# A change to a kernel

A Trainium2 kernel in Tile for eight cores. Each change is traced through the code before it is run; then its result is given, and at the end why.

## The inputs

From the reference program:

~~~python
kernel_name = 'mk_adaln_ffn_d2_seqx_r4_bd82c9'
~~~

The reference program's inputs, by name, type and shape, before any split over the cores:

~~~text
x: bfloat16 [64, 64, 1024]
cond_128: bfloat16 [64, 128]
fside_S_0: bfloat16 [64]
L0_cond_weight: bfloat16 [64, 16, 9]
L0_cond_c_weight: bfloat16 [64, 128]
L0_ffn_W_base: bfloat16 [1024, 1024]
L0_ffn_b_base: bfloat16 [1024]
L0_ffn_W_router: bfloat16 [8, 1024]
L0_ffn_lora_A: bfloat16 [8, 16, 1024]
L0_ffn_lora_B: bfloat16 [8, 1024, 16]
L1_cond_W0: bfloat16 [128, 128]
L1_cond_b0: bfloat16 [128]
L1_cond_W1: bfloat16 [128, 128]
L1_cond_b1: bfloat16 [128]
L1_cond_W2: bfloat16 [128, 8]
L1_cond_b2: bfloat16 [8]
L1_cond_weight: bfloat16 [8, 64, 64, 1]
L1_cond_bias_k: bfloat16 [8, 64]
L1_ffn_W_base: bfloat16 [1024, 1024]
L1_ffn_b_base: bfloat16 [1024]
L1_ffn_W_gate: bfloat16 [8, 1024]
L1_ffn_W_thr: bfloat16 [1024]
L1_ffn_b_thr: bfloat16 [1]
L1_ffn_A_w: bfloat16 [8, 16, 1024]
L1_ffn_B_w: bfloat16 [8, 1024, 16]
~~~

## The kernel

This version passes the check below.

~~~python
from concourse import mybir
import concourse.bass as bass
from contextlib import ExitStack
from concourse.libnrt import PhysicalAddress, get_dma_mask_from_physical, logical_to_physical_core_id
BF = mybir.dt.bfloat16
F32 = mybir.dt.float32
ALU = mybir.AluOpType
ACTF = mybir.ActivationFunctionType
AX = mybir.AxisListType
ALL = ("core_a", "core_b", "hbm")
P = 128
NS = 8
C = 64
L = 1024
KB = 8
XW = 1032
PA = 652
PB = 640
GO = 140
BIG = 3.0e38
CHUNKS = [(q, h * 512, 512) for q in range(3) for h in range(2)] + [(3, 0, 512), (3, 512, 256), (3, 768, 256)]
def input_shard_spec():
    return {
        "x": (ALL, None, None),
        "cond_128": (ALL, None),
        "L0_ffn_W_base": (None, ALL),
        "L0_ffn_W_router": (None, ALL),
        "L0_ffn_lora_A": (None, None, ALL),
        "L0_ffn_lora_B": (None, ALL, None),
        "L1_ffn_W_base": (None, ALL),
        "L1_ffn_W_gate": (None, ALL),
        "L1_ffn_W_thr": (ALL,),
        "L1_ffn_A_w": (None, None, ALL),
        "L1_ffn_B_w": (None, ALL, None),
    }
def kernel(tc, ins, outs):
    nc = tc.nc
    out = outs[0]
    groups = [list(range(8))]
    x = ins["x"]
    with (
        tc.sbuf_pool(name="const", bufs=1) as cp,
        tc.sbuf_pool(name="small", bufs=4) as sp,
        tc.psum_pool(name="pc", bufs=2) as pc,
        tc.psum_pool(name="pm", bufs=4) as pm,
        tc.psum_pool(name="ph", bufs=1) as ph,
        tc.psum_pool(name="pt", bufs=1) as pt,
        ExitStack() as stack,
    ):
        wta = [cp.tile([P, KB, PA], BF, name=f"wta{i}") for i in range(2)]
        wtb = [cp.tile([P, KB, PB], BF, name=f"wtb{i}") for i in range(2)]
        land = [cp.tile([P, 8, n], BF, name=f"land{i}") for i, (_, _, n) in enumerate(CHUNKS)]
        nch = len(CHUNKS)
        cc = stack.enter_context(tc.collective(
            replica_groups=groups, shared_outs=[*(t[:] for t in wta + wtb + land)], sems=nch + 4,
        ))
        order = stack.enter_context(tc.manual_schedule())
        gmask = cp.tile([C, 4], BF, name="gmask")
        nc.gpsimd.memset(gmask[:], 1.0)
        nc.gpsimd.affine_select(
            out=gmask[:], in_=gmask[:], compare_op=ALU.is_ge, fill=0.0, base=0,
            pattern=[[-16, 4]], channel_multiplier=1,
        )
        nc.gpsimd.affine_select(
            out=gmask[:], in_=gmask[:], compare_op=ALU.is_ge, fill=0.0, base=15,
            pattern=[[16, 4]], channel_multiplier=-1,
        )
        ident = cp.tile([P, P], BF, name="ident")
        nc.gpsimd.memset(ident[:], 1.0)
        nc.gpsimd.affine_select(
            out=ident[:], in_=ident[:], compare_op=ALU.is_equal, fill=0.0, base=0,
            pattern=[[-1, P]], channel_multiplier=1,
        )
        xt = [cp.tile([P, n, XW], BF, name=f"xx{i}") for i, n in enumerate((2, 2, 4))]
        xs = [(xt[0], 0), (xt[0], 1), (xt[1], 0), (xt[1], 1), (xt[2], 0), (xt[2], 1), (xt[2], 2), (xt[2], 3)]
        for t in xt:
            nc.vector.memset(t[:, :, 0:4], 0.0)
            nc.vector.memset(t[:, :, 1026:XW], 0.0)
        def load_x(eng, i, up):
            s = (slice(0, 2), slice(2, 4), slice(4, 8))[i]
            lo, o = (C, 3) if up else (0, 4)
            eng.dma_start(out=xt[i][lo:lo + C, :, o:o + L], in_=x[s].rearrange("n c l -> c n l"))
        cwn = cp.tile([C, 16, 9], BF, name="cwn")
        wn = [cp.tile([P, 8, P], BF, name=f"wn{i}") for i in range(2)]
        an = [cp.tile([P, P], BF, name=f"an{i}") for i in range(2)]
        bn = [cp.tile([P, 8, 16], BF, name=f"bn{i}") for i in range(2)]
        rn = [cp.tile([8 + i, P], BF, name=f"rn{i}") for i in range(2)]
        condn = cp.tile([NS, P], BF, name="condn")
        ccwn = cp.tile([C, P], BF, name="ccwn")
        fsb = cp.tile([P, C], BF, name="fsb")
        wc0 = cp.tile([P, P], BF, name="wc0")
        wc1 = cp.tile([P, P], BF, name="wc1")
        wc2 = cp.tile([P, 8], BF, name="wc2")
        bc0 = cp.tile([P, 1], BF, name="bc0")
        bc1 = cp.tile([P, 1], BF, name="bc1")
        b2b = cp.tile([P, 8], BF, name="b2b")
        wk = cp.tile([P, 4, C], BF, name="wk")
        bk = cp.tile([8, C], BF, name="bk")
        bth = cp.tile([P, 1], BF, name="bth")
        bb = [cp.tile([P, L], BF, name=f"bb{i}") for i in range(2)]
        nc.sync.dma_start(out=cwn[:], in_=ins["L0_cond_weight"][:, :, :])
        load_x(nc.scalar, 0, True)
        load_x(nc.sync, 0, False)
        nc.scalar.dma_start(out=wn[0][:], in_=ins["L0_ffn_W_base"].rearrange("(p b) d -> p b d", b=8))
        nc.sync.dma_start(out=an[0][:], in_=ins["L0_ffn_lora_A"].rearrange("e r d -> (e r) d"))
        nc.scalar.dma_start(out=rn[0][:], in_=ins["L0_ffn_W_router"][:, :])
        load_x(nc.sync, 1, False)
        load_x(nc.scalar, 1, True)
        load_x(nc.sync, 2, False)
        load_x(nc.scalar, 2, True)
        nc.gpsimd.dma_start(out=condn[:], in_=ins["cond_128"][:, :])
        nc.gpsimd.dma_start(out=ccwn[:], in_=ins["L0_cond_c_weight"][:, :])
        nc.gpsimd.dma_start(out=fsb[:], in_=ins["fside_S_0"][:].partition_broadcast(P))
        nc.gpsimd.dma_start(out=bn[0][:], in_=ins["L0_ffn_lora_B"].rearrange("e o r -> o e r"))
        nc.sync.dma_start(out=wc0[:], in_=ins["L1_cond_W0"][:, :])
        nc.sync.dma_start(out=bc0[:], in_=ins["L1_cond_b0"][:].rearrange("(p a) -> p a", a=1))
        nc.sync.dma_start(out=wc1[:], in_=ins["L1_cond_W1"][:, :])
        nc.sync.dma_start(out=bc1[:], in_=ins["L1_cond_b1"][:].rearrange("(p a) -> p a", a=1))
        nc.sync.dma_start(out=wc2[:], in_=ins["L1_cond_W2"][:, :])
        nc.sync.dma_start(out=b2b[:], in_=ins["L1_cond_b2"][:].partition_broadcast(P))
        pay = [cp.tile([P, PA + PB], BF, name=f"pay{i}") for i in range(2)]
        for i in range(2):
            nc.vector.memset(pay[i][:, P + 8 + i:GO], 0.0)
        def shard_transpose(i):
            tw = pm.tile([P, 8, P], BF, name="mm")
            for b in range(8):
                nc.tensor.transpose(tw[:, b, :], wn[i][:, b, :], ident[:])
            nr = 8 + i
            ta = pt.tile([P, P + 16], BF, name="t")
            nc.tensor.transpose(ta[:, 0:P], an[i][:], ident[:])
            nc.tensor.transpose(ta[:, P:P + nr], rn[i][:], ident[0:nr, 0:nr])
            d0 = pay[i][:, GO:PA].rearrange("d (p b) -> d b p", b=8)
            nc.scalar.copy(d0, tw[:, :, 0:64])
            nc.vector.tensor_copy(pay[i][:, 0:P + nr], ta[:, 0:P + nr])
            d1 = pay[i][:, PA:PA + 512].rearrange("d (p b) -> d b p", b=8)
            nc.vector.tensor_copy(d1, tw[:, :, 64:128])
        def shard_b(i):
            tb = pt.tile([P, P], BF, name="t")
            nc.tensor.transpose(tb[:], bn[i][:].rearrange("o e r -> o (e r)"), ident[:])
            nc.vector.tensor_copy(pay[i][:, PA + 512:PA + PB], tb[:])
        def gather(i, part):
            dst = (wta, wtb)[part][i]
            src = pay[i][:, 0:PA] if part == 0 else pay[i][:, PA:PA + PB]
            sem = cc.sems[nch + 2 * i + part]
            inc = cc.remote_dma_broadcast_einops(dst[:], src, remote_sem=sem, repeat="R p f -> S p R f")
            cc.wait_inc(sem, inc, acquire=[dst[:]])
        wrep = cp.tile([C, 10, 4, 16], BF, name="wrep")
        nc.vector.memset(wrep[:, 9], 0.0)
        nc.vector.tensor_tensor(
            wrep[:, 0:9], cwn[:].rearrange("c i k -> c k i").unsqueeze(2).to_broadcast([C, 9, 4, 16]),
            gmask[:].unsqueeze(1).unsqueeze(3).to_broadcast([C, 9, 4, 16]), op=ALU.mult,
        )
        tcw = pt.tile([P, 5, C], BF, name="t")
        for m in range(5):
            nc.tensor.transpose(
                tcw[:, m, :], wrep[:, 2 * m:2 * m + 2].rearrange("c k g i -> c (k g i)"), ident[0:C, 0:C]
            )
        cw = cp.tile([P, 5, C], BF, name="cw")
        nc.vector.tensor_copy(cw[:], tcw[:])
        y0 = [cp.tile([P, KB, P], BF, name=f"y0_{q}") for q in range(4)]
        sbc = cp.tile([P, NS * C], F32, name="sbc")
        def conv(q, hb):
            pcv = pm.tile([P, 4, P], F32, name="mm")
            for b in range(4):
                kb = hb * 4 + b
                for s in range(2):
                    t, j = xs[2 * q + s]
                    for m in range(5):
                        o = kb * P + 2 * m
                        nc.tensor.matmul(
                            pcv[:, b, s * C:(s + 1) * C], lhsT=t[:, j, o:o + P], rhs=cw[:, m, :],
                            start=(m == 0), stop=(m == 4),
                        )
            return pcv
        def conv_out(q, hb, pcv):
            nc.vector.tensor_tensor(
                y0[q][:, hb * 4:hb * 4 + 4, :], pcv[:],
                sbc[:, q * P:(q + 1) * P].unsqueeze(1).to_broadcast([P, 4, P]), op=ALU.add,
            )
        c00 = conv(0, 0)
        tct = pt.tile([P, 80], BF, name="t")
        nc.tensor.transpose(tct[:, 0:8], condn[:], ident[0:8, 0:8])
        nc.tensor.transpose(tct[:, 8:72], ccwn[:], ident[0:C, 0:C])
        ct = cp.tile([P, 72], BF, name="ct")
        nc.vector.tensor_copy(ct[:], tct[:, 0:72])
        condT, ccwT = ct[:, 0:8], ct[:, 8:72]
        shard_transpose(0)
        c01 = conv(0, 1)
        ps = ph.tile([P, NS, C], F32, name="h")
        for n in range(NS):
            nc.tensor.matmul(ps[:, n, :], lhsT=ct[:, n:n + 1].to_broadcast([P, P]), rhs=ccwT, start=True, stop=True)
        nc.vector.tensor_tensor(
            sbc[:].rearrange("p (n c) -> p n c", c=C), ps[:], fsb[:].unsqueeze(1).to_broadcast([P, NS, C]), op=ALU.add
        )
        conv_out(0, 0, c00)
        conv_out(0, 1, c01)
        gather(0, 0)
        c10 = conv(1, 0)
        shard_b(0)
        gather(0, 1)
        nc.gpsimd.dma_start(out=bb[0][:], in_=ins["L0_ffn_b_base"][:].partition_broadcast(P))
        nc.gpsimd.dma_start(out=wn[1][:], in_=ins["L1_ffn_W_base"].rearrange("(p b) d -> p b d", b=8))
        nc.gpsimd.dma_start(out=an[1][:], in_=ins["L1_ffn_A_w"].rearrange("e r d -> (e r) d"))
        nc.gpsimd.dma_start(out=rn[1][0:8, :], in_=ins["L1_ffn_W_gate"][:, :])
        nc.gpsimd.dma_start(out=rn[1][8:9, :], in_=ins["L1_ffn_W_thr"][:].rearrange("(a c) -> a c", a=1))
        nc.gpsimd.dma_start(out=bn[1][:], in_=ins["L1_ffn_B_w"].rearrange("e o r -> o e r"))
        nc.gpsimd.dma_start(out=bb[1][:], in_=ins["L1_ffn_b_base"][:].partition_broadcast(P))
        nc.sync.dma_start(
            out=wk[:], in_=ins["L1_cond_weight"].rearrange("(a k) o i z -> (k o) a (i z)", k=2)
        )
        nc.sync.dma_start(out=bk[:], in_=ins["L1_cond_bias_k"][:, :])
        nc.sync.dma_start(out=bth[:], in_=ins["L1_ffn_b_thr"][:].partition_broadcast(P))
        conv_out(1, 0, c10)
        c11 = conv(1, 1)
        conv_out(1, 1, c11)
        p1 = ph.tile([P, 8], F32, name="h")
        nc.tensor.matmul(p1[:], lhsT=wc0[:], rhs=condT, start=True, stop=True)
        h1 = cp.tile([P, 8], BF, name="h1")
        nc.scalar.activation(h1[:], p1[:], ACTF.Gelu, bias=bc0[:])
        c20 = conv(2, 0)
        conv_out(2, 0, c20)
        p2 = ph.tile([P, 8], F32, name="h")
        nc.tensor.matmul(p2[:], lhsT=wc1[:], rhs=h1[:], start=True, stop=True)
        h2 = cp.tile([P, 8], BF, name="h2")
        nc.scalar.activation(h2[:], p2[:], ACTF.Gelu, bias=bc1[:])
        c21 = conv(2, 1)
        conv_out(2, 1, c21)
        p3 = ph.tile([P, 8, 8], F32, name="h")
        for n in range(NS):
            nc.tensor.matmul(p3[:, n, :], lhsT=h2[:, n:n + 1].to_broadcast([P, P]), rhs=wc2[:], start=True, stop=True)
        lg = cp.tile([P, 8, 8], F32, name="lg")
        nc.vector.tensor_tensor(lg[:], p3[:], b2b[:].unsqueeze(1).to_broadcast([P, 8, 8]), op=ALU.add)
        lmx = cp.tile([P, 8], F32, name="lmx")
        nc.vector.reduce_max(lmx[:], lg[:], axis=AX.X)
        nc.vector.tensor_tensor(lg[:], lg[:], lmx[:].unsqueeze(2).to_broadcast([P, 8, 8]), op=ALU.subtract)
        nc.scalar.activation(lg[:], lg[:], ACTF.Exp)
        c30 = conv(3, 0)
        conv_out(3, 0, c30)
        lsm = cp.tile([P, 8], F32, name="lsm")
        nc.vector.reduce_sum(lsm[:], lg[:], axis=AX.X)
        nc.vector.reciprocal(lsm[:], lsm[:])
        att = cp.tile([P, 8, 8], F32, name="att")
        nc.vector.tensor_tensor(att[:], lg[:], lsm[:].unsqueeze(2).to_broadcast([P, 8, 8]), op=ALU.mult)
        attb = cp.tile([P, 64], BF, name="attb")
        nc.vector.tensor_copy(attb[:], att[:].rearrange("p n k -> p (n k)"))
        attP = cp.tile([P, 4, 8], F32, name="attP")
        av = att[:].rearrange("p (q s) k -> p q s k", s=2)
        nc.vector.tensor_copy(attP[0:C], av[0:C, :, 0, :])
        nc.vector.tensor_copy(attP[C:P], av[C:P, :, 1, :])
        nbth = cp.tile([P, 1], F32, name="nbth")
        nc.vector.tensor_scalar(nbth[:], bth[:], -1.0, None, op0=ALU.mult)
        c31 = conv(3, 1)
        conv_out(3, 1, c31)
        xb = cp.tile([P, 4, L], BF, name="xb")
        def residual(eng, q):
            for s, o in ((0, 4), (1, 3)):
                t, j = xs[2 * q + s]
                r = slice(s * C, (s + 1) * C)
                eng.tensor_tensor(xb[r, q, :], t[r, j, o:o + L], bb[0][r, :], op=ALU.add)
        aggb = cp.tile([P, NS * C], F32, name="aggb")
        attT = cp.tile([8, NS, P], BF, name="attT")
        def aggb_1():
            tat = pt.tile([8, NS, P], BF, name="t")
            for n in range(NS):
                nc.tensor.transpose(tat[:, n, :], attb[:, 8 * n:8 * n + 8], ident[:])
            nc.scalar.copy(attT[:], tat[:])
        def aggb_2():
            pab = pc.tile([P, NS * C], F32, name="cv")
            for n in range(NS):
                nc.tensor.matmul(pab[:, n * C:(n + 1) * C], lhsT=attT[:, n, :], rhs=bk[:], start=True, stop=True)
            nc.scalar.copy(aggb[:], pab[:])
        wkd = cp.tile([P, 4, 2, C], BF, name="wkd")
        wkT = cp.tile([P, 8, C], BF, name="wkT")
        prod = cp.tile([P, 4, C, 8], F32, name="prod")
        aggw = cp.tile([P, 4, C], F32, name="aggw")
        aggd = cp.tile([P, 4, 2, C], BF, name="aggd")
        def aggw_1():
            nc.vector.tensor_copy(wkd[:], wk[:].unsqueeze(2).to_broadcast([P, 4, 2, C]))
            twk = pt.tile([P, 4, 2, C], BF, name="t")
            for a in range(4):
                nc.tensor.transpose(
                    twk[:, a].rearrange("p k o -> p (k o)"), wkd[:, a].rearrange("p d i -> p (d i)"), ident[:]
                )
            nc.scalar.copy(wkT[:], twk[:].rearrange("p a k o -> p (a k) o"))
        def aggw_2():
            for q in range(4):
                nc.gpsimd.tensor_tensor(
                    prod[:, q], wkT[:].rearrange("p k o -> p o k"),
                    attP[:, q].unsqueeze(1).to_broadcast([P, C, 8]), op=ALU.mult,
                )
        def aggw_3():
            nc.vector.memset(aggd[:], 0.0)
            nc.vector.reduce_sum(aggw[:], prod[:], axis=AX.X)
            nc.vector.tensor_copy(aggd[0:C, :, 0, :], aggw[0:C])
            nc.vector.tensor_copy(aggd[C:P, :, 1, :], aggw[C:P])
        def lora_gate(layer, yt):
            nr = 8 + layer
            hp = ph.tile([P, P + 16], F32, name="h")
            for kb in range(KB):
                nc.tensor.matmul(
                    hp[:, 0:P + nr], lhsT=yt[:, kb, :], rhs=wta[layer][:, kb, 0:P + nr],
                    start=(kb == 0), stop=(kb == KB - 1),
                )
            lt = sp.tile([P, 16], F32, name="lt")
            nc.vector.tensor_copy(lt[:, 0:nr], hp[:, P:P + nr])
            nmx = sp.tile([P, 1], F32, name="nmx")
            ex = sp.tile([P, 8], F32, name="ex")
            w = sp.tile([P, 8], F32, name="w")
            ws = sp.tile([P, 1], F32, name="ws")
            if layer == 0:
                m8 = sp.tile([P, 8], F32, name="m8")
                nc.vector.max(m8[:], lt[:, 0:8])
                nc.vector.tensor_scalar(nmx[:], m8[:, 0:1], -1.0, None, op0=ALU.mult)
                nc.scalar.activation(ex[:], lt[:, 0:8], ACTF.Exp, bias=nmx[:])
                nc.vector.memset(m8[:, 2:8], BIG)
                mr = sp.tile([P, 8], F32, name="mr")
                nc.vector.match_replace(mr[:], m8[:], lt[:, 0:8], BIG)
                nc.vector.scalar_tensor_tensor(
                    w[:], mr[:], BIG, ex[:], op0=ALU.is_ge, op1=ALU.mult, accum_out=ws[:]
                )
            else:
                es = sp.tile([P, 1], F32, name="es")
                ez = sp.tile([P, 1], F32, name="ez")
                nc.vector.reduce_max(nmx[:], lt[:, 0:8], axis=AX.X, negate=True)
                nc.scalar.activation(ez[:], lt[:, 8:9], ACTF.Exp, bias=nbth[:], scale=-1.0)
                nc.scalar.activation(ex[:], lt[:, 0:8], ACTF.Exp, bias=nmx[:], accum_out=es[:])
                nc.vector.tensor_scalar(ez[:], ez[:], 1.0, None, op0=ALU.add)
                nc.vector.reciprocal(ez[:], ez[:])
                nc.vector.tensor_scalar(ez[:], ez[:], es[:], 0.125, op0=ALU.mult, op1=ALU.mult)
                nc.vector.tensor_scalar(w[:], ex[:], ez[:], 0.0, op0=ALU.subtract, op1=ALU.max)
                nc.vector.reduce_sum(ws[:], w[:], axis=AX.X)
                nc.vector.scalar_tensor_tensor(ws[:], ws[:], 0.0, ws[:], op0=ALU.is_equal, op1=ALU.add)
            rs = sp.tile([P, 1], F32, name="rs")
            nc.vector.reciprocal(rs[:], ws[:])
            nc.vector.tensor_scalar(w[:], w[:], rs[:], 2.0, op0=ALU.mult, op1=ALU.mult)
            hw = sp.tile([P, 8, 16], BF, name="hw")
            nc.vector.tensor_tensor(
                hw[:], hp[:, 0:P].rearrange("p (e r) -> p e r", r=16),
                w[:].unsqueeze(2).to_broadcast([P, 8, 16]), op=ALU.mult,
            )
            return hw
        def ffn(layer, yt, pieces, extra=()):
            hw = lora_gate(layer, yt)
            extra = list(extra)
            accs = []
            hT = None
            def base(acc, c0, n, kb):
                w = wta[layer][:, kb, GO + c0:GO + c0 + n] if c0 < 512 else wtb[layer][:, kb, c0 - 512:c0 - 512 + n]
                nc.tensor.matmul(acc[:, 0:n], lhsT=yt[:, kb, :], rhs=w, start=(kb == 0), stop=False)
            def finish(acc, c0, n, evict):
                nc.tensor.matmul(
                    acc[:, 0:n], lhsT=hT[:], rhs=wtb[layer][:, c0 // P:(c0 + n) // P, 512:PB], start=False, stop=True
                )
                evict(acc[:, 0:n], c0, n)
            for i, (c0, n, evict) in enumerate(pieces):
                acc = pm.tile([P, 512], F32, name="mm")
                for kb in range(KB):
                    base(acc, c0, n, kb)
                    if i == 1 and kb == 2:
                        ht = pt.tile([P, P], BF, name="t")
                        nc.tensor.transpose(ht[:], hw[:].rearrange("p e r -> p (e r)"), ident[:])
                        hT = sp.tile([P, P], BF, name="hT")
                        nc.scalar.copy(hT[:], ht[:])
                    if i == 1 and kb == 5:
                        finish(*accs[0])
                if i == 0:
                    accs.append((acc, c0, n, evict))
                else:
                    finish(acc, c0, n, evict)
                if extra:
                    extra.pop(0)()
            for e in extra:
                e()
        x1 = [cp.tile([P, L], BF, name=f"x1_{q}") for q in range(4)]
        x1b = [cp.tile([P, L], BF, name=f"x1b_{q}") for q in range(4)]
        def layer0(q, extra=()):
            def evict(acc, c0, n):
                nc.vector.tensor_tensor(x1[q][:, c0:c0 + n], acc, xb[:, q, c0:c0 + n], op=ALU.add)
            ffn(0, y0[q], [(0, 512, evict), (512, 512, evict)], extra)
            nc.gpsimd.tensor_tensor(x1b[q][:], x1[q][:], bb[1][:], op=ALU.add)
        def mix(q):
            for hb in range(2):
                pcv = pc.tile([P, 4, P], F32, name="cv")
                for b in range(4):
                    kb = hb * 4 + b
                    nc.tensor.matmul(
                        pcv[:, b, :], lhsT=x1[q][:, kb * P:(kb + 1) * P],
                        rhs=aggd[:, q].rearrange("p d o -> p (d o)"), start=True, stop=True,
                    )
                nc.vector.tensor_tensor(
                    y0[q][:, hb * 4:hb * 4 + 4, :], pcv[:],
                    aggb[:, q * P:(q + 1) * P].unsqueeze(1).to_broadcast([P, 4, P]), op=ALU.add,
                )
        def layer1(q):
            pieces = []
            for i, (cq, c0, n) in enumerate(CHUNKS):
                if cq == q:
                    def evict(acc, c0, n, i=i):
                        nc.vector.tensor_tensor(land[i][:, 0, :], acc, x1b[q][:, c0:c0 + n], op=ALU.add)
                    pieces.append((c0, n, evict))
            ffn(1, y0[q], pieces)
        residual(nc.vector, 0)
        layer0(0, [lambda: (aggb_1(), residual(nc.vector, 1)), lambda: (aggw_1(), aggw_2())])
        shard_transpose(1)
        layer0(1, [lambda: (aggb_2(), shard_b(1)), lambda: aggw_3()])
        gather(1, 0)
        gather(1, 1)
        residual(nc.gpsimd, 2)
        mix(0)
        layer0(2)
        residual(nc.vector, 3)
        mix(1)
        layer1(0)
        layer0(3)
        mix(2)
        layer1(1)
        mix(3)
        layer1(2)
        layer1(3)
        outv = out.rearrange("(R q s) c l -> q (s c) R l", q=4, s=2)
        def phys(rank, arm):
            chip = arm.logical - arm.logical % 8
            return logical_to_physical_core_id(chip + rank, arm.node_id_4, trn_type="TRN2")
        for arm in tc.SwitchCoreId([mybir.EngineType.Pool, mybir.EngineType.SP], n=256):
            me = arm.logical % 8
            root = phys(0, arm)
            if me == 0:
                cc.wait_entry_barrier(synchronizes=[land[0][:]])
                total = sum(get_dma_mask_from_physical(phys(r, arm), root).bit_count() for r in range(1, 8))
                for i, (q, c0, n) in enumerate(CHUNKS):
                    cc.wait_inc(cc.sems[i], total, acquire=[land[i][:]])
                    nc.sync.dma_start(out=outv[q, :, :, c0:c0 + n], in_=land[i][:])
            else:
                to = PhysicalAddress.from_phys(root, node_id=arm.node_id_4)
                mask = get_dma_mask_from_physical(phys(me, arm), root)
                for i in range(nch):
                    cc.remote_dma(
                        land[i][:, me, :], land[i][:, 0, :], remote_sem=cc.sems[i],
                        pid=to.pnc, routing_id=to.rid, dma_engine_mask=mask,
                    )
~~~

## The check

Each version is built for the chip and then run in the instruction-level simulator with its race detector on. The run must end, and the outputs must be finite and agree with the reference within bounds. A version can fail by a data race, a semaphore race, a deadlock, NaN or inf, wrong values, a read of memory that it has not written, or a refusal by the build. The simulator fills memory that was never written with NaN and refuses most reads of bytes that still belong to an earlier tile. Tile gives a tile its slot at its first write; tiles of one tag take their slots in the order in which the code first writes them, while other ready work may be reordered; a deadlock over slots is found when the kernel is built.

## Change 1, to the kernel above

~~~diff
--- before.py
+++ after.py
@@ -41,9 +41,8 @@
     with (
         tc.sbuf_pool(name="const", bufs=1) as cp,
         tc.sbuf_pool(name="small", bufs=4) as sp,
-        tc.psum_pool(name="pc", bufs=2) as pc,
-        tc.psum_pool(name="pm", bufs=4) as pm,
-        tc.psum_pool(name="ph", bufs=1) as ph,
+        tc.psum_pool(name="pm", bufs=5) as pm,
+        tc.psum_pool(name="ph", bufs=2) as ph,
         tc.psum_pool(name="pt", bufs=1) as pt,
         ExitStack() as stack,
     ):
@@ -55,6 +54,15 @@
             replica_groups=groups, shared_outs=[*(t[:] for t in wta + wtb + land)], sems=nch + 4,
         ))
         order = stack.enter_context(tc.manual_schedule())
+        zero = cp.tile([P, 512], BF, name="zero")
+        nc.vector.memset(zero[:], 0.0)
+        junk = cp.tile([P, 1], F32, name="junk")
+        nc.scalar.activation(junk[:], zero[:, 0:1], ACTF.Gelu)
+        def warm(n):
+            pw = ph.tile([P, 512], F32, name="h")
+            for _ in range(n):
+                nc.tensor.matmul(pw[:], lhsT=zero[:, 0:P], rhs=zero[:], start=True, stop=True)
+        warm(6)
         gmask = cp.tile([C, 4], BF, name="gmask")
         nc.gpsimd.memset(gmask[:], 1.0)
         nc.gpsimd.affine_select(
@@ -71,6 +79,17 @@
             out=ident[:], in_=ident[:], compare_op=ALU.is_equal, fill=0.0, base=0,
             pattern=[[-1, P]], channel_multiplier=1,
         )
+        kmask = cp.tile([P, 8], BF, name="kmask")
+        def build_kmask():
+            nc.gpsimd.memset(kmask[:], 1.0)
+            nc.gpsimd.affine_select(
+                out=kmask[:], in_=kmask[:], compare_op=ALU.is_ge, fill=0.0, base=0,
+                pattern=[[-8, 8]], channel_multiplier=1,
+            )
+            nc.gpsimd.affine_select(
+                out=kmask[:], in_=kmask[:], compare_op=ALU.is_ge, fill=0.0, base=7,
+                pattern=[[8, 8]], channel_multiplier=-1,
+            )
         xt = [cp.tile([P, n, XW], BF, name=f"xx{i}") for i, n in enumerate((2, 2, 4))]
         xs = [(xt[0], 0), (xt[0], 1), (xt[1], 0), (xt[1], 1), (xt[2], 0), (xt[2], 1), (xt[2], 2), (xt[2], 3)]
         for t in xt:
@@ -95,7 +114,8 @@
         bc1 = cp.tile([P, 1], BF, name="bc1")
         b2b = cp.tile([P, 8], BF, name="b2b")
         wk = cp.tile([P, 4, C], BF, name="wk")
-        bk = cp.tile([8, C], BF, name="bk")
+        bk = cp.tile([P, C], BF, name="bk")
+        nc.vector.memset(bk[:], 0.0)
         bth = cp.tile([P, 1], BF, name="bth")
         bb = [cp.tile([P, L], BF, name=f"bb{i}") for i in range(2)]
         nc.sync.dma_start(out=cwn[:], in_=ins["L0_cond_weight"][:, :, :])
@@ -112,12 +132,18 @@
         nc.gpsimd.dma_start(out=ccwn[:], in_=ins["L0_cond_c_weight"][:, :])
         nc.gpsimd.dma_start(out=fsb[:], in_=ins["fside_S_0"][:].partition_broadcast(P))
         nc.gpsimd.dma_start(out=bn[0][:], in_=ins["L0_ffn_lora_B"].rearrange("e o r -> o e r"))
+        build_kmask()
         nc.sync.dma_start(out=wc0[:], in_=ins["L1_cond_W0"][:, :])
+        nc.sync.dma_start(
+            out=wk[:], in_=ins["L1_cond_weight"].rearrange("(a k) o i z -> (k o) a (i z)", k=2)
+        )
         nc.sync.dma_start(out=bc0[:], in_=ins["L1_cond_b0"][:].rearrange("(p a) -> p a", a=1))
         nc.sync.dma_start(out=wc1[:], in_=ins["L1_cond_W1"][:, :])
         nc.sync.dma_start(out=bc1[:], in_=ins["L1_cond_b1"][:].rearrange("(p a) -> p a", a=1))
         nc.sync.dma_start(out=wc2[:], in_=ins["L1_cond_W2"][:, :])
         nc.sync.dma_start(out=b2b[:], in_=ins["L1_cond_b2"][:].partition_broadcast(P))
+        nc.sync.dma_start(out=bk[0:8, :], in_=ins["L1_cond_bias_k"][:, :])
+        nc.sync.dma_start(out=bth[:], in_=ins["L1_ffn_b_thr"][:].partition_broadcast(P))
         pay = [cp.tile([P, PA + PB], BF, name=f"pay{i}") for i in range(2)]
         for i in range(2):
             nc.vector.memset(pay[i][:, P + 8 + i:GO], 0.0)
@@ -177,14 +203,16 @@
                 y0[q][:, hb * 4:hb * 4 + 4, :], pcv[:],
                 sbc[:, q * P:(q + 1) * P].unsqueeze(1).to_broadcast([P, 4, P]), op=ALU.add,
             )
+        warm(2)
         c00 = conv(0, 0)
+        shard_transpose(0)
         tct = pt.tile([P, 80], BF, name="t")
         nc.tensor.transpose(tct[:, 0:8], condn[:], ident[0:8, 0:8])
         nc.tensor.transpose(tct[:, 8:72], ccwn[:], ident[0:C, 0:C])
         ct = cp.tile([P, 72], BF, name="ct")
         nc.vector.tensor_copy(ct[:], tct[:, 0:72])
         condT, ccwT = ct[:, 0:8], ct[:, 8:72]
-        shard_transpose(0)
+        gather(0, 0)
         c01 = conv(0, 1)
         ps = ph.tile([P, NS, C], F32, name="h")
         for n in range(NS):
@@ -192,24 +220,18 @@
         nc.vector.tensor_tensor(
             sbc[:].rearrange("p (n c) -> p n c", c=C), ps[:], fsb[:].unsqueeze(1).to_broadcast([P, NS, C]), op=ALU.add
         )
+        shard_b(0)
         conv_out(0, 0, c00)
         conv_out(0, 1, c01)
-        gather(0, 0)
-        c10 = conv(1, 0)
-        shard_b(0)
-        gather(0, 1)
-        nc.gpsimd.dma_start(out=bb[0][:], in_=ins["L0_ffn_b_base"][:].partition_broadcast(P))
         nc.gpsimd.dma_start(out=wn[1][:], in_=ins["L1_ffn_W_base"].rearrange("(p b) d -> p b d", b=8))
         nc.gpsimd.dma_start(out=an[1][:], in_=ins["L1_ffn_A_w"].rearrange("e r d -> (e r) d"))
         nc.gpsimd.dma_start(out=rn[1][0:8, :], in_=ins["L1_ffn_W_gate"][:, :])
         nc.gpsimd.dma_start(out=rn[1][8:9, :], in_=ins["L1_ffn_W_thr"][:].rearrange("(a c) -> a c", a=1))
+        gather(0, 1)
+        nc.gpsimd.dma_start(out=bb[0][:], in_=ins["L0_ffn_b_base"][:].partition_broadcast(P))
         nc.gpsimd.dma_start(out=bn[1][:], in_=ins["L1_ffn_B_w"].rearrange("e o r -> o e r"))
         nc.gpsimd.dma_start(out=bb[1][:], in_=ins["L1_ffn_b_base"][:].partition_broadcast(P))
-        nc.sync.dma_start(
-            out=wk[:], in_=ins["L1_cond_weight"].rearrange("(a k) o i z -> (k o) a (i z)", k=2)
-        )
-        nc.sync.dma_start(out=bk[:], in_=ins["L1_cond_bias_k"][:, :])
-        nc.sync.dma_start(out=bth[:], in_=ins["L1_ffn_b_thr"][:].partition_broadcast(P))
+        c10 = conv(1, 0)
         conv_out(1, 0, c10)
         c11 = conv(1, 1)
         conv_out(1, 1, c11)
@@ -234,6 +256,9 @@
         nc.vector.reduce_max(lmx[:], lg[:], axis=AX.X)
         nc.vector.tensor_tensor(lg[:], lg[:], lmx[:].unsqueeze(2).to_broadcast([P, 8, 8]), op=ALU.subtract)
         nc.scalar.activation(lg[:], lg[:], ACTF.Exp)
+        wkd = cp.tile([P, 4, 2, C], BF, name="wkd")
+        wkT = cp.tile([P, 8, C], BF, name="wkT")
+        nc.vector.tensor_copy(wkd[:], wk[:].unsqueeze(2).to_broadcast([P, 4, 2, C]))
         c30 = conv(3, 0)
         conv_out(3, 0, c30)
         lsm = cp.tile([P, 8], F32, name="lsm")
@@ -241,14 +266,29 @@
         nc.vector.reciprocal(lsm[:], lsm[:])
         att = cp.tile([P, 8, 8], F32, name="att")
         nc.vector.tensor_tensor(att[:], lg[:], lsm[:].unsqueeze(2).to_broadcast([P, 8, 8]), op=ALU.mult)
-        attb = cp.tile([P, 64], BF, name="attb")
-        nc.vector.tensor_copy(attb[:], att[:].rearrange("p n k -> p (n k)"))
+        attb = cp.tile([P, P], BF, name="attb")
+        nc.vector.memset(attb[:, C:P], 0.0)
+        nc.vector.tensor_copy(attb[:, 0:C], att[:].rearrange("p n k -> p (n k)"))
         attP = cp.tile([P, 4, 8], F32, name="attP")
         av = att[:].rearrange("p (q s) k -> p q s k", s=2)
         nc.vector.tensor_copy(attP[0:C], av[0:C, :, 0, :])
         nc.vector.tensor_copy(attP[C:P], av[C:P, :, 1, :])
         nbth = cp.tile([P, 1], F32, name="nbth")
         nc.vector.tensor_scalar(nbth[:], bth[:], -1.0, None, op0=ALU.mult)
+        twk = pt.tile([P, 4, 2, C], BF, name="t")
+        for a in range(4):
+            nc.tensor.transpose(
+                twk[:, a].rearrange("p k o -> p (k o)"), wkd[:, a].rearrange("p d i -> p (d i)"), ident[:]
+            )
+        nc.scalar.copy(wkT[:], twk[:].rearrange("p a k o -> p (a k) o"))
+        krep = cp.tile([P, 16, 8], BF, name="krep")
+        nc.gpsimd.tensor_copy(krep[:], ident[:, 0:8].unsqueeze(1).to_broadcast([P, 16, 8]))
+        pbk = ph.tile([P, C], F32, name="h")
+        nc.tensor.matmul(
+            pbk[:], lhsT=krep[:].rearrange("p n k -> p (n k)"), rhs=bk[:], start=True, stop=True
+        )
+        bkn = cp.tile([P, C], BF, name="bkn")
+        nc.scalar.copy(bkn[:], pbk[:])
         c31 = conv(3, 1)
         conv_out(3, 1, c31)
         xb = cp.tile([P, 4, L], BF, name="xb")
@@ -258,41 +298,28 @@
                 r = slice(s * C, (s + 1) * C)
                 eng.tensor_tensor(xb[r, q, :], t[r, j, o:o + L], bb[0][r, :], op=ALU.add)
         aggb = cp.tile([P, NS * C], F32, name="aggb")
-        attT = cp.tile([8, NS, P], BF, name="attT")
+        attT = cp.tile([P, P], BF, name="attT")
+        bkd = cp.tile([P, NS, C], BF, name="bkd")
         def aggb_1():
-            tat = pt.tile([8, NS, P], BF, name="t")
-            for n in range(NS):
-                nc.tensor.transpose(tat[:, n, :], attb[:, 8 * n:8 * n + 8], ident[:])
+            tat = pt.tile([P, P], BF, name="t")
+            nc.tensor.transpose(tat[:], attb[:], ident[:])
             nc.scalar.copy(attT[:], tat[:])
         def aggb_2():
-            pab = pc.tile([P, NS * C], F32, name="cv")
-            for n in range(NS):
-                nc.tensor.matmul(pab[:, n * C:(n + 1) * C], lhsT=attT[:, n, :], rhs=bk[:], start=True, stop=True)
+            pab = pm.tile([P, NS * C], F32, name="mm")
+            nc.tensor.matmul(pab[:], lhsT=attT[:], rhs=bkd[:].rearrange("p n o -> p (n o)"), start=True, stop=True)
             nc.scalar.copy(aggb[:], pab[:])
-        wkd = cp.tile([P, 4, 2, C], BF, name="wkd")
-        wkT = cp.tile([P, 8, C], BF, name="wkT")
         prod = cp.tile([P, 4, C, 8], F32, name="prod")
         aggw = cp.tile([P, 4, C], F32, name="aggw")
         aggd = cp.tile([P, 4, 2, C], BF, name="aggd")
-        def aggw_1():
-            nc.vector.tensor_copy(wkd[:], wk[:].unsqueeze(2).to_broadcast([P, 4, 2, C]))
-            twk = pt.tile([P, 4, 2, C], BF, name="t")
-            for a in range(4):
-                nc.tensor.transpose(
-                    twk[:, a].rearrange("p k o -> p (k o)"), wkd[:, a].rearrange("p d i -> p (d i)"), ident[:]
-                )
-            nc.scalar.copy(wkT[:], twk[:].rearrange("p a k o -> p (a k) o"))
-        def aggw_2():
-            for q in range(4):
-                nc.gpsimd.tensor_tensor(
-                    prod[:, q], wkT[:].rearrange("p k o -> p o k"),
-                    attP[:, q].unsqueeze(1).to_broadcast([P, C, 8]), op=ALU.mult,
-                )
-        def aggw_3():
-            nc.vector.memset(aggd[:], 0.0)
-            nc.vector.reduce_sum(aggw[:], prod[:], axis=AX.X)
-            nc.vector.tensor_copy(aggd[0:C, :, 0, :], aggw[0:C])
-            nc.vector.tensor_copy(aggd[C:P, :, 1, :], aggw[C:P])
+        def agg_prod(eng, q):
+            eng.tensor_tensor(
+                prod[:, q], wkT[:].rearrange("p k o -> p o k"),
+                attP[:, q].unsqueeze(1).to_broadcast([P, C, 8]), op=ALU.mult,
+            )
+        def agg_sum(q):
+            nc.vector.reduce_sum(aggw[:, q], prod[:, q], axis=AX.X)
+            nc.vector.tensor_copy(aggd[0:C, q, 0, :], aggw[0:C, q])
+            nc.vector.tensor_copy(aggd[C:P, q, 1, :], aggw[C:P, q])
         def lora_gate(layer, yt):
             nr = 8 + layer
             hp = ph.tile([P, P + 16], F32, name="h")
@@ -339,48 +366,48 @@
                 w[:].unsqueeze(2).to_broadcast([P, 8, 16]), op=ALU.mult,
             )
             return hw
-        def ffn(layer, yt, pieces, extra=()):
-            hw = lora_gate(layer, yt)
-            extra = list(extra)
-            accs = []
-            hT = None
-            def base(acc, c0, n, kb):
-                w = wta[layer][:, kb, GO + c0:GO + c0 + n] if c0 < 512 else wtb[layer][:, kb, c0 - 512:c0 - 512 + n]
-                nc.tensor.matmul(acc[:, 0:n], lhsT=yt[:, kb, :], rhs=w, start=(kb == 0), stop=False)
-            def finish(acc, c0, n, evict):
-                nc.tensor.matmul(
-                    acc[:, 0:n], lhsT=hT[:], rhs=wtb[layer][:, c0 // P:(c0 + n) // P, 512:PB], start=False, stop=True
-                )
-                evict(acc[:, 0:n], c0, n)
-            for i, (c0, n, evict) in enumerate(pieces):
-                acc = pm.tile([P, 512], F32, name="mm")
-                for kb in range(KB):
-                    base(acc, c0, n, kb)
-                    if i == 1 and kb == 2:
-                        ht = pt.tile([P, P], BF, name="t")
-                        nc.tensor.transpose(ht[:], hw[:].rearrange("p e r -> p (e r)"), ident[:])
-                        hT = sp.tile([P, P], BF, name="hT")
-                        nc.scalar.copy(hT[:], ht[:])
-                    if i == 1 and kb == 5:
-                        finish(*accs[0])
-                if i == 0:
-                    accs.append((acc, c0, n, evict))
-                else:
-                    finish(acc, c0, n, evict)
-                if extra:
-                    extra.pop(0)()
-            for e in extra:
-                e()
+        class Ffn:
+            def __init__(self, layer, yt, pieces):
+                self.layer, self.yt, self.pieces = layer, yt, pieces
+                self.accs = {}
+            def gate(self):
+                self.hw = lora_gate(self.layer, self.yt)
+            def base(self, i, lo=0, hi=KB):
+                c0, n, _ = self.pieces[i]
+                if lo == 0:
+                    self.accs[i] = pm.tile([P, 512], F32, name="mm")
+                wa, wb = wta[self.layer], wtb[self.layer]
+                for kb in range(lo, hi):
+                    w = wa[:, kb, GO + c0:GO + c0 + n] if c0 < 512 else wb[:, kb, c0 - 512:c0 - 512 + n]
+                    nc.tensor.matmul(self.accs[i][:, 0:n], lhsT=self.yt[:, kb, :], rhs=w, start=(kb == 0), stop=False)
+            def turn(self):
+                ht = pt.tile([P, P], BF, name="t")
+                nc.tensor.transpose(ht[:], self.hw[:].rearrange("p e r -> p (e r)"), ident[:])
+                self.hT = sp.tile([P, P], BF, name="hT")
+                nc.scalar.copy(self.hT[:], ht[:])
+            def finish(self, i):
+                c0, n, evict = self.pieces[i]
+                acc = self.accs[i][:, 0:n]
+                b = wtb[self.layer][:, c0 // P:(c0 + n) // P, 512:PB]
+                nc.tensor.matmul(acc, lhsT=self.hT[:], rhs=b, start=False, stop=True)
+                evict(acc, c0, n)
+            def tail(self):
+                self.base(1, 0, 4)
+                self.turn()
+                self.base(1, 4, 8)
+                self.finish(0)
+                self.finish(1)
         x1 = [cp.tile([P, L], BF, name=f"x1_{q}") for q in range(4)]
         x1b = [cp.tile([P, L], BF, name=f"x1b_{q}") for q in range(4)]
-        def layer0(q, extra=()):
+        def layer0(q):
             def evict(acc, c0, n):
                 nc.vector.tensor_tensor(x1[q][:, c0:c0 + n], acc, xb[:, q, c0:c0 + n], op=ALU.add)
-            ffn(0, y0[q], [(0, 512, evict), (512, 512, evict)], extra)
-            nc.gpsimd.tensor_tensor(x1b[q][:], x1[q][:], bb[1][:], op=ALU.add)
+            return Ffn(0, y0[q], [(0, 512, evict), (512, 512, evict)])
+        def add_b1(eng, q):
+            eng.tensor_tensor(x1b[q][:], x1[q][:], bb[1][:], op=ALU.add)
         def mix(q):
             for hb in range(2):
-                pcv = pc.tile([P, 4, P], F32, name="cv")
+                pcv = pm.tile([P, 4, P], F32, name="mm")
                 for b in range(4):
                     kb = hb * 4 + b
                     nc.tensor.matmul(
@@ -398,25 +425,81 @@
                     def evict(acc, c0, n, i=i):
                         nc.vector.tensor_tensor(land[i][:, 0, :], acc, x1b[q][:, c0:c0 + n], op=ALU.add)
                     pieces.append((c0, n, evict))
-            ffn(1, y0[q], pieces)
+            return Ffn(1, y0[q], pieces)
+        f0 = [layer0(q) for q in range(4)]
+        f1 = [layer1(q) for q in range(4)]
+        nc.vector.memset(aggd[:], 0.0)
+        nc.gpsimd.tensor_tensor(
+            bkd[:], bkn[:].unsqueeze(1).to_broadcast([P, NS, C]),
+            kmask[:].unsqueeze(2).to_broadcast([P, NS, C]), op=ALU.mult,
+        )
+        f0[0].gate()
+        aggb_1()
+        agg_prod(nc.vector, 0)
+        agg_sum(0)
         residual(nc.vector, 0)
-        layer0(0, [lambda: (aggb_1(), residual(nc.vector, 1)), lambda: (aggw_1(), aggw_2())])
+        f0[0].base(0)
+        aggb_2()
         shard_transpose(1)
-        layer0(1, [lambda: (aggb_2(), shard_b(1)), lambda: aggw_3()])
+        f0[1].gate()
         gather(1, 0)
+        shard_b(1)
         gather(1, 1)
+        for q in (1, 2, 3):
+            agg_prod(nc.gpsimd, q)
         residual(nc.gpsimd, 2)
+        f0[0].tail()
+        add_b1(nc.gpsimd, 0)
+        residual(nc.vector, 1)
+        f0[1].base(0)
         mix(0)
-        layer0(2)
+        f0[1].base(1)
+        f0[1].turn()
+        f1[0].gate()
+        f0[1].finish(0)
+        f0[1].finish(1)
+        add_b1(nc.gpsimd, 1)
+        agg_sum(1)
+        f1[0].base(0)
+        f0[2].gate()
+        f1[0].tail()
+        agg_sum(2)
         residual(nc.vector, 3)
+        f0[2].base(0)
         mix(1)
-        layer1(0)
-        layer0(3)
+        f0[2].base(1)
+        f0[2].turn()
+        f1[1].gate()
+        f0[2].finish(0)
+        f0[2].finish(1)
+        add_b1(nc.vector, 2)
+        agg_sum(3)
+        f1[1].base(0)
+        f0[3].gate()
+        f1[1].tail()
+        f0[3].base(0)
         mix(2)
-        layer1(1)
+        f0[3].base(1)
+        f0[3].turn()
+        f1[2].gate()
+        f0[3].finish(0)
+        f0[3].finish(1)
+        add_b1(nc.vector, 3)
+        f1[2].base(0)
         mix(3)
-        layer1(2)
-        layer1(3)
+        f1[2].base(1)
+        f1[2].turn()
+        f1[3].gate()
+        f1[2].finish(0)
+        f1[2].finish(1)
+        f1[3].base(0)
+        f1[3].base(1, 0, 4)
+        f1[3].turn()
+        f1[3].base(1, 4, 8)
+        f1[3].finish(0)
+        f1[3].finish(1)
+        f1[3].base(2)
+        f1[3].finish(2)
         outv = out.rearrange("(R q s) c l -> q (s c) R l", q=4, s=2)
         def phys(rank, arm):
             chip = arm.logical - arm.logical % 8
~~~

### Trace

1. The hunks in order.
 - Pools: `pc` goes, `pm` 4→5, `ph` 1→2, `pt` stays 1.
 - `zero`, `junk`, `warm(6)`: new SBUF tiles, and an unread PSUM tile under tag "h".
 - `kmask` and `build_kmask`: GpSimd, [128,8].
 - `bk` grows to [128,64] with a memset; the DMA fills rows 0:8.
 - `wk`, `bk` and `bth` loads move earlier on sync.
 - `warm(2)`; `shard_transpose(0)` before `tct`; `gather(0, 0)` before `c01`; `shard_b(0)` before `conv_out`; `gather(0, 1)` after four layer-1 loads.
 - `wkd`, `wkT` and `twk` move before `c31`; `attb` widens to 128 columns; `krep`, `pbk` and `bkn` are new.
 - `attT`, `bkd` and one-matmul `aggb_2`; `agg_prod`/`agg_sum` per q.
 - `ffn` becomes class `Ffn`; `mix` and `aggb_2` use tag "mm".
 - A new interleaved main sequence.

2. PSUM space. Every tile is at most 2 KiB: `[P, 8, P]` BF is 2048 bytes and `[P, 512]` F32 is 2048. 5+2+1 = 8 banks, exactly the eight the Trainium skill's PSUM page gives. No "cv" user remains: `pab` and `pcv` now come from `pm`. SBUF adds about 1024 (`zero`) + 1024 (`bkd`) + 256 + 128 + small, and `attT` falls from 2048 to 256 bytes, so growth is below 1 KiB.

3. Warm-up. `zero` is fully memset before `lhsT=zero[:, 0:P], rhs=zero[:]` and before `zero[:, 0:1]` is activated. The products are finite zeros in a 512-column fp32 bank. Nothing reads `pw`; its last use is its last matmul, so "h" comes free for `ps`. All writers are TensorE in order.

4. Is `bk` partly unwritten? `nc.vector.memset(bk[:], 0.0)` precedes `bk[0:8, :]` from DMA, overlapping, so Tile orders them. `krep[c,n,k] = ident[c,k]`; column p = 8n+k of the flattened lhsT selects row k. Hence `pbk[p,o] = bk[p%8,o]`: p=0 gives row 0, p=61 row 5, p=127 row 7. Rows 8..127 of krep are zero and meet zeros, not NaN. `bkn` reads PSUM on ScalarE, legal; GpSimd touches only SBUF copies (`ident`, `bkn`, `kmask`).

5. The mask. First select keeps p-8n ≥ 0, second keeps 7-p+8n ≥ 0: column n holds ones on p = 8n..8n+7. n=0 gives 0..7, n=7 gives 56..63; rows 64..127 are zero. `bkd[p,n,o]` is therefore bk[k,o] only at p=8n+k. `attb` has columns 0:64 from att and 64:128 memset, so `attT[8n+k,:] = att[n,k]` and the single matmul gives sum over k of att[n,k]·bk[k,o]. That equals the old eight matmuls; bf16 copies of bf16 values are exact. N = 512 fits one bank.

6. `wkd`/`twk`. The `wk` DMA is now before the `wkd` copy in code. `twk` is read only by `nc.scalar.copy(wkT[:], ...)`. `agg_prod` and `agg_sum` slice q: `prod[:, q]` is [128,64,8], the reduction gives [128,64], and the half copies [64,64] land on aggd's diagonal; the aggd memset stands before `agg_sum(0)`.

7. Payload and gathers. `gather(0, 0)` reads pay[0][:,0:652]: columns 0:136 from `ta`, 136:140 from memset, 140:652 from `d0`. All precede it. `gather(0, 1)` reads 652:1292: `d1` fills 512 columns, `shard_b(0)` the last 128, earlier in code. For layer 1, `gather(1, 0)` now precedes `shard_b(1)`, whose write starts at 652+512, disjoint from the source 0:652. Does the earlier sending overwrite a peer's live data? wta/wtb are written only by these gathers, and each layer and part keeps its own tile and semaphore `nch + 2*i + part`, so no increment is shared. Readers follow `acquire=[dst[:]]`.

8. Slot cycles. Tag "t" (one slot): tcw, ta, tct, tb, twk, tat, ta, tb, then one `ht` per `turn`; each is copied out before the next is written. Tag "h" (two): each hp's last reader is the `hw` product inside its own gate; pbk is copied at once. Tag "mm" (five), where most are open in code order: `f0[1].base(0)` holds one, `mix(0)` one at a time, each added out before the next is written, then `f0[1].base(1)` one: two at most. Around layer-1 shards, f0[0]'s accumulator and pab, then tw in place of pab: two. At the end f1[3] holds two, finishes both, then takes piece 2. In code order every release lies before the first write that needs its slot, so no cycle.

9. Small pool, four slots. `hw` outstanding: f0[0] and f0[1], then f1[0] and f0[2], then f1[1] and f0[3]; two at a time. `hT` is consumed by finishes right after `turn`. No reuse before use.

10. Main order. `mix(0)` overwrites y0[0] after f0[0]'s gate, base and tail read it; it reads x1[0] (tail), aggd q0 and aggb (both earlier). `f1[0].tail` reads x1b[0] after `add_b1(nc.gpsimd, 0)`. Middle: `mix(1)` follows f0[1]'s two finishes and `agg_sum(1)`; xb q=2 is written before `f0[2].finish`. Last: `mix(3)` follows f0[3]'s finishes, `agg_sum(3)` precedes it, and `add_b1(nc.vector, 3)` precedes f1[3]'s evictions. `residual(nc.vector, 3)` precedes `f0[3].finish`.

11. Is an accumulation broken by interleaving? Each accumulator owns a bank; its `start=(kb == 0)` clears only that bank, and the split 0..4, 4..8 issues kb=0 once. `turn` writes bank "t". The finish closes with `start=False, stop=True`. CHUNKS for q=3 gives three pieces; bases 1 and 2 take wtb columns 0:256 and 256:512. Evict closures bind i by default and q by function argument.

12. Ranking: nothing found. The riskiest new access is the 128-row contraction through `bk`, `krep` and `attb`, closed by the memsets of `bk[:]` and `attb[:, C:P]`; next is slot pressure in "mm". The forecast is that it passes, with residual doubt about the moved gathers' unseen waits.

Verdict before the run: it passes the check (chance of passing: 88 in 100).

### Result

The version passed the check.

## Why change 1 passed

A near version read memory that it had not written, or went out of bounds:

~~~text
concourse.bass_interp.WorkerFailure: Worker process crashed during simulation: 1 (exit code 1), 2 (exit code 1), 3 (exit code 1), 4 (exit code 1), 5 (exit code 1), 6 (exit code 1), 7 (exit code 1), 8 (exit code 1)
Worker 1 raised ValueError: bkn_174: access pattern [[512, 8], [1, 512]] at element offset 0, with 2-byte elements, spans bytes [0, 1024) of each partition, counted from the tensor's first byte there, but the tensor's bytes there are [0, 128). On trn2 a run past the end does not wrap into the next partition: it lands on whatever is allocated after the tensor in the same one. Keep the access inside the tensor, or allocate one tensor that covers the whole range
[cut]
~~~

From that version to this one (the hunks that bear on the fault; 2 others are left out):

~~~diff
--- before.py
+++ after.py
@@ -115,5 +115,6 @@
         b2b = cp.tile([P, 8], BF, name="b2b")
         wk = cp.tile([P, 4, C], BF, name="wk")
-        bkn = cp.tile([C, C], BF, name="bkn")
+        bk = cp.tile([P, C], BF, name="bk")
+        nc.vector.memset(bk[:], 0.0)
         bth = cp.tile([P, 1], BF, name="bth")
         bb = [cp.tile([P, L], BF, name=f"bb{i}") for i in range(2)]
@@ -142,8 +143,5 @@
         nc.sync.dma_start(out=wc2[:], in_=ins["L1_cond_W2"][:, :])
         nc.sync.dma_start(out=b2b[:], in_=ins["L1_cond_b2"][:].partition_broadcast(P))
-        nc.sync.dma_start(
-            out=bkn[:].rearrange("(n k) o -> n k o", k=8),
-            in_=ins["L1_cond_bias_k"][:, :].unsqueeze(0).to_broadcast([8, 8, C]),
-        )
+        nc.sync.dma_start(out=bk[0:8, :], in_=ins["L1_cond_bias_k"][:, :])
         nc.sync.dma_start(out=bth[:], in_=ins["L1_ffn_b_thr"][:].partition_broadcast(P))
         pay = [cp.tile([P, PA + PB], BF, name=f"pay{i}") for i in range(2)]
@@ -284,4 +282,12 @@
             )
         nc.scalar.copy(wkT[:], twk[:].rearrange("p a k o -> p (a k) o"))
+        krep = cp.tile([P, 16, 8], BF, name="krep")
+        nc.gpsimd.tensor_copy(krep[:], ident[:, 0:8].unsqueeze(1).to_broadcast([P, 16, 8]))
+        pbk = ph.tile([P, C], F32, name="h")
+        nc.tensor.matmul(
+            pbk[:], lhsT=krep[:].rearrange("p n k -> p (n k)"), rhs=bk[:], start=True, stop=True
+        )
+        bkn = cp.tile([P, C], BF, name="bkn")
+        nc.scalar.copy(bkn[:], pbk[:])
         c31 = conv(3, 1)
         conv_out(3, 1, c31)
~~~

The easiest place to break was spreading eight bias rows over partitions. The near version did it in one DMA, to `bkn[:].rearrange("(n k) o -> n k o", k=8)` on a `[C, C]` BF tile. The message prints that destination as `[[512, 8], [1, 512]]`: 8 partitions of 512 elements, 1024 bytes each, where `bkn` has 128. The 512 is 8 rows of 64 elements, because k is a later dim, and a later dim runs along the partition rather than moving to another. That rule is in the message and in the Trainium skill's DMA page, and they agree.

This version loads `out=bk[0:8, :]`: eight partitions through dim 0, 128 bytes in each. The replication moves to the TensorE. `krep` holds `ident[:, 0:8]` sixteen times, so output partition p of `pbk` gets row p%8, and `nc.scalar.copy(bkn[:], pbk[:])` brings it back as [128, 64]. The contraction has 128 rows, so `nc.vector.memset(bk[:], 0.0)` is needed: rows 8 to 127 would otherwise hold NaN, which zeros in `krep` do not cancel. That it would fail without the memset is not run.

On a chip. No chip run of this version is shown, and a pass in the simulator leaves that open.

The trace in hindsight. The forecast was right. Step 4 decided it: the memset before the DMA of `bk[0:8, :]`, and `krep` selecting row p%8, where 61%8 is 5. It tested for unwritten rows, but never whether a DMA's later dims step partitions, the fault the near version had.

Step 9 is false where it says "`hT` is consumed by finishes right after `turn`": `f1[0].gate()` stands between `f0[1].turn()` and `f0[1].finish(0)`, and `self.base(1, 4, 8)` stands between them in `tail`. Its conclusion on slots stands.

The doubt in step 12 about the moved gathers is settled for the checker: the later readers of `dst` wait through `acquire=[dst[:]]`, and the run passed.

To carry over. When a change replicates rows over SBUF partitions, check that each DMA's SBUF-side pattern reaches partitions through dim 0 only and that its bytes per partition fit the tile. If a matmul does the replication instead, check that every contracted row is written.
